# A change to a kernel

A Trainium2 kernel in raw Bass. Each change is traced through the code before it is run; then its result is given, and at the end why.

## The inputs

From the reference program:

~~~python
kernel_name = 'mk_pixart_seq_d4_seqx_r4_32abc5'
~~~

The reference program's inputs, by name, type and shape:

~~~text
x: float32 [16, 256, 256]
cond_1024: float32 [16, 256]
ctx_1024: float32 [16, 77, 256]
mask_BxS2_bf1: bool [16, 77]
mask_SxS_bk0: bool [256, 256]
L0_xcond_adaLN_W: float32 [256, 2304]
L0_xcond_adaLN_b: float32 [2304]
L0_xcond_norm1_w: float32 [256]
L0_xcond_qkv_W: float32 [256, 768]
L0_xcond_attn_out_W: float32 [256, 256]
L0_xcond_normc_w: float32 [256]
L0_xcond_cq_W: float32 [256, 256]
L0_xcond_ck_W: float32 [256, 256]
L0_xcond_cv_W: float32 [256, 256]
L0_xcond_co_W: float32 [256, 256]
L0_xcond_norm2_w: float32 [256]
L0_xcond_mlp_W1: float32 [256, 1024]
L0_xcond_mlp_b1: float32 [1024]
L0_xcond_mlp_W2: float32 [1024, 256]
L0_xcond_mlp_b2: float32 [256]
L1_xcond_Wq: float32 [256, 256]
L1_xcond_bq: float32 [256]
L1_xcond_Wkv: float32 [256, 512]
L1_xcond_bkv: float32 [512]
L1_xcond_Wp: float32 [256, 256]
L1_xcond_bp: float32 [256]
L1_xcond_Wss_q: float32 [256, 512]
L1_xcond_bss_q: float32 [512]
L1_xcond_Wss_kv: float32 [256, 512]
L1_xcond_bss_kv: float32 [512]
L2_xcond_W_mod: float32 [256, 1536]
L2_xcond_b_mod: float32 [1536]
L2_xcond_W_qkv: float32 [256, 768]
L2_xcond_b_qkv: float32 [768]
L2_xcond_W_proj: float32 [256, 256]
L2_xcond_b_proj: float32 [256]
L2_xcond_W_qc: float32 [256, 256]
L2_xcond_b_qc: float32 [256]
L2_xcond_W_kvc: float32 [256, 512]
L2_xcond_b_kvc: float32 [512]
L2_xcond_W_cproj: float32 [256, 256]
L2_xcond_b_cproj: float32 [256]
L2_xcond_W_mlp1: float32 [256, 1024]
L2_xcond_b_mlp1: float32 [1024]
L2_xcond_W_mlp2: float32 [1024, 256]
L2_xcond_b_mlp2: float32 [256]
L3_xcond_ln1_w: float32 [512, 256]
L3_xcond_ln1_b: float32 [512]
L3_xcond_ln2_w: float32 [512, 256]
L3_xcond_ln2_b: float32 [512]
L3_xcond_ln3_w: float32 [512, 256]
L3_xcond_ln3_b: float32 [512]
L3_xcond_qkv_w: float32 [768, 256]
L3_xcond_sa_out_w: float32 [256, 256]
L3_xcond_q_w: float32 [256, 256]
L3_xcond_k_w: float32 [256, 256]
L3_xcond_v_w: float32 [256, 256]
L3_xcond_ca_out_w: float32 [256, 256]
L3_xcond_ffn_w1: float32 [1024, 256]
L3_xcond_ffn_b1: float32 [1024]
L3_xcond_ffn_w2: float32 [256, 1024]
L3_xcond_ffn_b2: float32 [256]
~~~

## The kernel

This version passes the check below. Parts that the changes do not touch are left out, as marked.

~~~python
from contextlib import ExitStack
import concourse.bass as bass
from concourse import mybir
F32 = mybir.dt.float32
F32R = mybir.dt.float32r
BF16 = mybir.dt.bfloat16
U8 = mybir.dt.uint8
ALU = mybir.AluOpType
ACT = mybir.ActivationFunctionType
AX_X = mybir.AxisListType.X
P = 128
B, S, D = 16, 256, 256
H, HD = 16, 16
CTX = 77
CTXP = CTX + 1
FF = 4 * D
TC = S // P
FC = D // P
FFC = FF // P
PAIRS = H // 2
SCALE = HD ** -0.5
MASKED = 2.0 ** 120
VW = 32
VC = HD + 1
HG = P // VW
NG = H // HG
HALVES = 2
PER_HALF = NG // HALVES
SLOTS = 6
# ... lines 30 to 35 left out
QUERIES = 4
# ... lines 37 to 75 stand in the diff
HOP = {"pe": 0.29, "act": 0.21, "dve": 0.14, "pool": 0.12, "sp": 0.1}
TABLE = 1.28
ISSUE = {"ldw": 2.5, "zq": 0.63, "lh": 1.26, "ll": 0.63, "sd": 0.63}
TILES = {"S": "rows", "ST": "rows", "W": "columns"}
# ... lines 80 to 82 left out
    whole, mask, context = blk.whole, 1 if blk.mask else 0, not blk.whole and j == 1
# ... lines 84 to 114 left out
    def __init__(self, job, k, blk, name, j, eng, after, fill):
        self.job, self.li, self.seq, self.slot = job, job // B, job % B, job % SLOTS
        self.k, self.blk, self.name, self.j, self.eng, self.fill = k, blk, name, j, eng, fill
        self.after = [a for a in after if a is not None]
        self.before, self.cost = [], cost(blk, name, j)
        self.takes, self.gives = rings_of(blk, name, j)
        self.buf = self.n = None
        self.prior, self.got, self.times = {}, {}, {}
def rings_of(blk, name, j):
    takes, gives = (), ()
# ... lines 125 to 152 left out
    if name == "ldx":
        takes += ("x_in",)
# ... lines 155 to 160 stand in the diff
    if name == "W" and j == NG - 1:
        gives += ("own",) if blk.whole else ("cross",)
    if name == "pv":
        takes, gives = takes + ("back",), gives + ("gen",)
# ... lines 165 to 173 left out
class Program:
    def __init__(self):
        self.step, self.steps, self.ends, self.weights = {}, [], {}, {}
        for job in range(len(LAYERS) * B):
            self.job_steps(job)
        for st in self.steps:
            for a in st.after:
                a.before.append(st)
        for st in reversed(self.steps):
            st.rank = st.cost + HOP[st.eng] + max([b.rank for b in st.before if b.job == st.job], default=0.0)
        self.run()
    def add(self, job, k, blk, name, j, eng, after, fill=None):
        st = Step(job, k, blk, name, j, eng, after, fill)
        self.step[job, k, name, j] = st
# ... lines 188 to 208 stand in the diff
            ln = add("ln", 0, "dve", [last, left])
            nx = add("nx", 0, "dve", [add("rs", 0, "pool", [ln])])
            xT = add("xT", 0, "pe", [nx])
            xe = add("xe", 0, "act", [xT], xT)
            xb = add("xb", 0, "pool", [nx, ready, gate, None if k else kept]) if blk.out_bias else None
# ... lines 214 to 226 stand in the diff
            up = add("up", j, "pe", [xe, ready])
            ups.append(add("ge", j, "act", [up], up))
        for c in range(TC):
# ... lines 230 to 236 stand in the diff
            low = add("lo", j, "dve", [high], None if blk.rope else fill)
            none = add("zq", j, "sp", [xe]) if j == 0 else None
            return [add("lh", j, "sp", [add("ph", j, "act", [high]), none]), add("ll", j, "sp", [add("pw", j, "sp", [low]), none])]
        if blk.whole:
            qkv = add("qkv", 0, "pe", [xe, ready])
            queries = high_and_low(0, qkv)
            qkv = add("qkv", 1, "pe", [xe, ready, qkv])
            keys = high_and_low(1, qkv)
# ... lines 245 to 260 stand in the diff
        for u in range(blk.uses):
            rows = add("S", u, "pe", queries + keys)
# ... lines 263 to 280 left out
        for h in range(HALVES if blk.whole else 1):
            atT = add("atT", h, "pe", divided[h:h + 1] if blk.whole else divided)
            joined.append(add("ae", h, "act", [atT], atT))
        out = add("out", 0, "pe", joined)
# ... lines 285 to 295 stand in the diff
        table, now, events, left = None, 0.0, [], len(self.steps)
        for st in self.steps:
# ... lines 298 to 312 left out
            was, self.tiles = self.tiles, TILES.get(st.name, "whole")
# ... lines 314 to 324 left out
        while left:
            started = False
            for eng in ENGINES:
                if busy[eng] > now + 1e-9:
                    continue
# ... lines 330 to 336 stand in the diff
                if st.name in loads:
# ... lines 338 to 389 left out
        for order in self.order.values():
            seen = {}
            for st in order:
                for key in ((st.name, st.slot, st.j), (st.name, st.slot), st.name, (st.name, "rope", st.blk.rope),
                            (st.name, st.slot, "way", st.j, st.blk.whole or st.j == 0)):
                    seen[key] = seen.get(key, 0) + 1
                st.nth_part, st.nth, st.nth_all = seen[st.name, st.slot, st.j], seen[st.name, st.slot], seen[st.name]
                st.nth_rope = seen[st.name, "rope", st.blk.rope]
                st.nth_way = seen[st.name, st.slot, "way", st.j, st.blk.whole or st.j == 0]
def chunks_of(blk, h):
    return [h] if blk.whole else list(range(FC))
def column(n):
    return n % (PAIRS // FC) * FC + n // (PAIRS // FC)
def dit_stack(nc, a):
    plan = Program()
    step = plan.step
    keep = ExitStack()
    with keep:
        def sb(name, shape, dt=F32, stack=keep):
            return stack.enter_context(nc.sbuf_tensor(name, shape, dt))
        def sem(name):
            return keep.enter_context(nc.semaphore(name))
        def per_slot(name, shape, dt=F32):
            return [sb(f"{name}{s}", shape, dt) for s in range(SLOTS)]
# ... lines 414 to 416 left out
        gen = [keep.enter_context(nc.psum_tensor(f"gen{b}", [P, 512], F32)) for b in range(GEN)]
# ... lines 418 to 422 left out
        b_qk = sb("b_qk", [P, 6, FC])
        mod_all = sb("mod_all", [P, B, N_MOD * 2 * FC])
        maskq = sb("maskq", [P, 2, TC * S], BF16)
        maskk = sb("maskk", [P, 2, TC * S], BF16)
# ... lines 427 to 429 left out
        x_dram = nc.dram_tensor("x_scratch", (B, S, D), F32, kind="Internal").ap()
        parts_dram = nc.dram_tensor("parts_scratch", (SLOTS, 3, P, 2, FC * S), F32, kind="Internal").ap()
# ... lines 432 to 453 left out
        adaln_loaded = {key: sem(f"adaln_loaded_{key}") for key in ("L0", "L1q", "L1kv", "L2", "L3a", "L3b", "L3c")}
# ... lines 455 to 467 left out
        with ExitStack() as pro:
# ... lines 469 to 471 left out
            ada = {"L0": sb("ada0", [P, FC, 9 * D], F32, pro), "L1q": sb("ada1q", [P, FC, 2 * D], F32, pro),
                   "L1kv": sb("ada1kv", [P, FC, 2 * D], F32, pro), "L2": sb("ada2", [P, FC, 6 * D], F32, pro),
                   "L3a": sb("ada3a", [P, FC, 2 * D], F32, pro), "L3b": sb("ada3b", [P, FC, 2 * D], F32, pro),
                   "L3c": sb("ada3c", [P, FC, 2 * D], F32, pro)}
# ... lines 476 to 479 left out
            gates = sb("gates", [B, N_GATE * D], F32, pro)
# ... lines 481 to 507 left out
            with nc.Block() as block:
# ... lines 509 to 591 left out
                def _(pe):
# ... lines 593 to 611 left out
                    for g, (key, col, silu) in enumerate(gate_src):
                        c = siluT if silu else condT
                        out = banks[g // 2][0:B, g % 2 * D:g % 2 * D + D]
                        for kc in range(FC):
                            pe.matmul(out, c[:, kc, :], ada[key][:, kc, col:col + D], start=kc == 0, stop=False)
# ... lines 617 to 626 stand in the diff
        gate = [sb(f"gate{i}", [P, D]) for i in range(GATES)]
        xhat = per_slot("xhat", [P, TC, D])
# ... lines 629 to 639 stand in the diff
        rstd = per_slot("rstd", [P, TC])
        c_stats = per_slot("c_stats", [CTX, 6])
        c_mean_var = per_slot("c_mean_var", [CTX, 2])
        c_var_eps = per_slot("c_var_eps", [CTX, 1])
# ... lines 644 to 647 left out
# ... lines 648 to 670 stand in the diff
        x_stored = slot_sems("x_stored")
        var_ready, rstd_ready, xhat_ready = (sem(n) for n in ("var_ready", "rstd_ready", "xhat_ready"))
        c_var_ready, c_rstd_ready, chat_ready = (sem(n) for n in ("c_var_ready", "c_rstd_ready", "chat_ready"))
        max_turned, hi_done, lo_done = (sem(n) for n in ("max_turned", "hi_done", "lo_done"))
        high_stored, low_stored, parts_placed = ([slot_sems(f"{n}{way}_") for way in range(3)]
                                                 for n in ("high_stored", "low_stored", "parts_placed"))
# ... lines 677 to 680 left out
        gen_full = [sem(f"gen_full{b}") for b in range(GEN)]
        gen_moved = [sem(f"gen_moved{b}") for b in range(GEN)]
        score_full = [sem(f"score_full{b}") for b in range(SCORES)]
        max_done = [sem(f"max_done{b}") for b in range(SCORES)]
# ... lines 685 to 707 stand in the diff
            return gen_full[fill.buf], fill.nf + 1
        def moved(fill):
            return gen_moved[fill.buf], fill.n + 1
        def score_filled(fill):
            return score_full[fill.buf], fill.nf + 1
# ... lines 713 to 719 stand in the diff
        def stored(job):
# ... lines 721 to 730 left out
        def queries_of(st):
# ... lines 732 to 737 stand in the diff
            return rows_ready[st.j][st.slot], 16 * st.nth_part
        def width(st):
            return FC * CTXP if way(st) == 2 else FC * S
        def wait_parts(eng, st):
            eng.wait_ge(*stored_high(of(st, "ph", st.j)))
            eng.wait_ge(*stored_low(of(st, "pw", st.j)))
        def way(st):
            return st.j if st.blk.whole or st.j == 0 else 2
# ... lines 746 to 751 left out
        def stored_low(pw):
            return low_stored[way(pw)][pw.slot], 16 * pw.nth_way
# ... lines 754 to 760 stand in the diff
            return key_columns(t) if way(st) == 2 else t[:, :].rearrange("p (c k) -> p c k", c=FC)
        with nc.Block() as block:
            @block.sync
            def _(sp):
                def load_x(st):
# ... lines 766 to 771 left out
                    if st.li:
                        sp.wait_ge(*stored(st.job - B))
                    src = x_dram if st.li else a["x"]
                    sp.dma_start(x_in[buf][:, :, :], src[st.seq].rearrange("(c p) d -> p c d", p=P)).then_inc(x_loaded[buf], 16)
                def load_context(st):
                    buf, freed = st.got["ctx_in"], st.prior["ctx_in"]
                    if freed is not None:
# ... lines 779 to 785 stand in the diff
                    sp.dma_start(gate[buf][:, :], src).then_inc(gate_loaded[buf], 16)
                def store_low(st):
                    n = width(st)
                    sp.wait_ge(*lo_finished(of(st, "lo", st.j)))
                    sp.dma_start(parts_dram[st.slot, way(st), :, 1, 0:n], parts_of(st).bitcast(F32)[:, 1, 0:n]).then_inc(low_stored[way(st)][st.slot], 16)
                def rows_of(st):
                    stack = (lambda: queries_of(st), lambda: k_self[own(st)], lambda: k_cross[cross_of(st)])[way(st)]()
# ... lines 793 to 822 left out
                def store_x(st):
                    s = st.slot
                    sp.wait_ge(*moved(ends_in(st.job)))
                    dst = a["out"] if st.li == len(LAYERS) - 1 else x_dram
                    sp.dma_start(dst[st.seq].rearrange("(c p) d -> p c d", p=P), x[s][:, :, :]).then_inc(x_stored[s], 16)
                def load_weights(st):
# ... lines 829 to 836 stand in the diff
                    elif st.name == "ldc":
# ... lines 838 to 854 left out
                for s in range(SLOTS):
                    sp.wait_ge(x_stored[s], 16 * len(range(s, len(LAYERS) * B, SLOTS)))
            @block.tensor
            def _(pe):
# ... lines 859 to 867 stand in the diff
# ... lines 868 to 876 left out
                def project(out, xT, weight, cols):
                    for fc in range(FC):
                        mm = pe.matmul(out, xT[:, fc], weight[:, fc, cols], start=fc == 0, stop=fc == FC - 1)
                    return mm
# ... lines 881 to 898 left out
                def project_in(st):
                    s, blk, j = st.slot, st.blk, st.j
                    context = not blk.whole and j > 0
                    pe.wait_ge(*moved(of(st, "cT" if context else "xT")))
# ... lines 903 to 919 stand in the diff
                        for t in range(2):
                            rows, first = slice(64 * t, 64 * t + 64), 64 - 64 * half
# ... lines 922 to 1000 left out
                def transpose_output(st):
# ... lines 1002 to 1009 left out
                    mm.then_inc(gen_full[st.buf], 1)
                def project_out(st):
                    s, blk = st.slot, st.blk
                    for h in range(HALVES if blk.whole else 1):
# ... lines 1014 to 1020 stand in the diff
                    pe.wait_ge(*moved(of(st, "xT")))
                    wait_weights(st)
                    buf = fill(st)
# ... lines 1024 to 1030 stand in the diff
                    for j in range(FFC // 2):
# ... lines 1032 to 1038 stand in the diff
                        transpose_tokens(st)
# ... lines 1040 to 1060 left out
            def _(act):
# ... lines 1062 to 1070 left out
                        act.wait_ge(weighed, before.nth_all)
                def store_high(st):
                    n = width(st)
                    act.wait_ge(hi_done, of(st, "hi", st.j).nth_all)
# ... lines 1075 to 1081 stand in the diff
                for st in plan.order["act"]:
                    s, blk, j = st.slot, st.blk, st.j
                    if st.name == "xe":
# ... lines 1085 to 1090 left out
                        ins.then_inc(gen_moved[st.fill.buf], 1)
                    elif st.name == "ce":
# ... lines 1093 to 1101 stand in the diff
                        if blk.whole:
# ... lines 1103 to 1140 left out
                    elif st.name == "ae":
                        act.wait_ge(*filled(st.fill))
                        chunks = chunks_of(blk, j)
# ... lines 1144 to 1152 stand in the diff
                        fn = ACT.Gelu_apprx_tanh if blk.gelu == "tanh" else ACT.Gelu
# ... lines 1154 to 1157 left out
            def _(pool):
                n_gated, read = 0, None
                for st in plan.order["pool"]:
# ... lines 1161 to 1164 left out
                    elif st.name == "crs":
                        pool.wait_ge(c_var_ready, of(st, "cl").nth_all)
                        pool.tensor_tensor(c_rstd[s][:, :], c_var_eps[s][:, :], minus_half[0:CTX, 0:1], ALU.pow).then_inc(c_rstd_ready, 1)
                    elif st.name == "xb":
# ... lines 1169 to 1176 stand in the diff
                                pool.wait_ge(biased, read.nth_all)
                            n_gated, read = n_gated + 1, st
                            pool.tensor_tensor(gated_bias[:, :], add[:, :], gate[gate_of(st)][:, :], ALU.mult).then_inc(gated, 1)
# ... lines 1180 to 1183 left out
            def _(dve):
# ... lines 1185 to 1189 left out
                def statistics(st):
# ... lines 1191 to 1198 left out
                    dve.memset(pause[:, :], 0.0)
# ... lines 1200 to 1206 stand in the diff
                    for c in range(TC):
                        ins = dve.tensor_scalar(xhat[s][:, c, :], src[:, c, :], mean_var[s][:, c, 0:1], rstd[s][:, c:c + 1],
                                                ALU.subtract, ALU.mult)
                    ins.then_inc(xhat_ready, 1)
                def context_statistics(st):
                    s, ctx = st.slot, of(st, "ldc")
                    dve.wait_ge(*loaded_context(ctx))
# ... lines 1214 to 1220 stand in the diff
                    dve.tensor_scalar(ctx[:, :], ctx[:, :], c_mean_var[s][:, 0:1], c_rstd[s][:, 0:1],
                                      ALU.subtract, ALU.mult).then_inc(chat_ready, 1)
                def turn(st):
# ... lines 1224 to 1236 left out
                    link(dve.tensor_tensor(other, other, table(st, sinT), ALU.mult))
# ... lines 1238 to 1248 stand in the diff
                    dve.wait_ge(hi_done, of(st, "hi", j).nth_all)
# ... lines 1250 to 1259 left out
                    else:
# ... lines 1261 to 1273 stand in the diff
                            dve.wait_ge(weighed, before.nth_all)
                        dve.tensor_tensor(v_cross[cross_of(st)][:, :, 0:HD], src, vb, ALU.add).then_inc(gen_moved[st.fill.buf], 1)
                        return
# ... lines 1277 to 1283 stand in the diff
                    ins.then_inc(gen_moved[st.fill.buf], 1)
# ... lines 1285 to 1369 left out
    def get(name):
        return np.ascontiguousarray(inputs[name])
# ... lines 1372 to 1389 left out
    mask = np.asarray(inputs["mask_SxS_bk0"])
# ... lines 1391 to 1423 left out
~~~

## The check

Each version is built for the chip and then run in the instruction-level simulator with its race detector on. The run must end, and the outputs must be finite and agree with the reference within bounds. A version can fail by a data race, a semaphore race, a deadlock, NaN or inf, wrong values, a read of memory that it has not written, or a refusal by the build. The simulator fills memory that was never written with NaN and refuses most reads of bytes that still belong to an earlier tile.

## Change 1, to the kernel above

~~~diff
--- before.py
+++ after.py
@@ -37,39 +37,33 @@
 CROSS = 3
 GATES = 2
 OWN = 2
-MAXIMA = 3
+MAXIMA = 2
 X_IN = 2
 CTX_IN = 2
+CTX_T = 2
 class Block:
-    def __init__(self, kind, mod=None, rope=False, mask=False, gate=None, qkv_bias=False, out_bias=False,
-                 ctx=None, ctx_mod=None, gelu=None):
-        self.kind, self.mod, self.rope, self.mask, self.gate = kind, mod, rope, mask, gate
-        self.qkv_bias, self.out_bias, self.ctx, self.ctx_mod, self.gelu = qkv_bias, out_bias, ctx, ctx_mod, gelu
+    def __init__(self, of, kind, area, eps, mod=None, rope=None, mask=False, gate=None, qk_bias=None, out_bias=False,
+                 ctx=None, ctx_mod=None, gelu=None, behind=None):
+        self.of, self.kind, self.area, self.eps, self.behind = of, kind, area, eps, behind
+        self.mod, self.rope, self.mask, self.gate = mod, rope, mask, gate
+        self.qk_bias, self.out_bias, self.ctx, self.ctx_mod, self.gelu = qk_bias, out_bias, ctx, ctx_mod, gelu
+        self.qkv_bias = qk_bias is not None
         self.whole = kind == "self"
         self.uses = PAIRS if self.whole else PAIRS // 2
         self.per_group = 2 if self.whole else 1
-class Layer:
-    def __init__(self, name, eps, rope_period, mod0, mods, gate0, gates, blocks):
-        self.name, self.eps, self.rope_period, self.blocks = name, eps, rope_period, blocks
-        self.mod0, self.mods, self.gate0, self.gates = mod0, mods, gate0, gates
-        self.kinds = [b.kind for b in blocks]
 LAYERS = [
-    Layer("L0", 1e-5, P, 0, 3, 0, 3, [
-        Block("self", mod=0, rope=True, mask=True, gate=0),
-        Block("cross", mod=1, gate=1, mask=True, ctx="raw"),
-        Block("mlp", mod=2, gate=2, out_bias=True, gelu="tanh")]),
-    Layer("L1", 1e-5, None, 3, 2, None, 0, [
-        Block("cross", mod=0, qkv_bias=True, out_bias=True, ctx="norm", ctx_mod=1)]),
-    Layer("L2", 1e-6, None, 5, 2, 3, 2, [
-        Block("self", mod=0, qkv_bias=True, out_bias=True, gate=0),
-        Block("cross", qkv_bias=True, out_bias=True, ctx="norm"),
-        Block("mlp", mod=1, gate=1, out_bias=True, gelu="tanh")]),
-    Layer("L3", 1e-5, S, 7, 3, None, 0, [
-        Block("self", mod=0, rope=True),
-        Block("cross", mod=1, rope=True, ctx="raw"),
-        Block("mlp", mod=2, out_bias=True, gelu="erf")]),
+    [Block("L0", "self", "A", 1e-5, mod=0, rope=P, mask=True, gate=0),
+     Block("L0", "cross", "B", 1e-5, mod=1, gate=1, mask=True, ctx="raw"),
+     Block("L0", "mlp", "M", 1e-5, mod=2, gate=2, out_bias=True, gelu="tanh")],
+    [Block("L1", "cross", "C", 1e-5, mod=3, qk_bias=0, out_bias=True, ctx="norm", ctx_mod=4, behind=(0, 0)),
+     Block("L2", "self", "A", 1e-6, mod=5, qk_bias=2, out_bias=True, gate=3),
+     Block("L2", "cross", "B", 1e-6, qk_bias=4, out_bias=True, ctx="norm"),
+     Block("L2", "mlp", "M", 1e-6, mod=6, gate=4, out_bias=True, gelu="tanh")],
+    [Block("L3", "self", "C", 1e-5, mod=7, rope=S),
+     Block("L3", "cross", "A", 1e-5, mod=8, rope=S, ctx="raw"),
+     Block("L3", "mlp", "M", 1e-5, mod=9, out_bias=True, gelu="erf")],
 ]
-KINDS = ["self", "cross", "mlp"]
+AREAS = ["A", "B", "C", "M"]
 N_MOD = 10
 N_GATE = 5
 ENGINES = ("pe", "act", "dve", "pool", "sp")
@@ -155,6 +149,10 @@
     if name == "ldc":
         takes += ("ctx_in",)
     if name == "cT":
+        takes += ("ctxT",)
+    if name == "qkv" and j == 2 and not blk.whole:
+        gives += ("ctxT",)
+    if name == "cT":
         gives += ("ctx_in",)
     if name == "W" and j % PER_HALF == 0:
         takes += ("gen",)
@@ -188,21 +186,22 @@
         self.steps.append(st)
         return st
     def load_weights(self, li):
-        for k, blk in enumerate(LAYERS[li].blocks):
-            before = [i for i in range(li) if blk.kind in LAYERS[i].kinds]
-            users = [self.ends[before[-1] * B + seq, blk.kind] for seq in range(B)] if before else []
-            self.weights[li, blk.kind] = self.add(li * B, k, blk, "ldw", 0, "sp", users)
+        for k, blk in enumerate(LAYERS[li]):
+            before = blk.behind or max(((i, n) for i in range(li + 1) for n in range(len(LAYERS[i]))
+                                        if (i, n) < (li, k) and LAYERS[i][n].area == blk.area), default=None)
+            users = [self.ends[before[0] * B + seq, before[1]] for seq in range(B)] if before else []
+            self.weights[li, k] = self.add(li * B, k, blk, "ldw", 0, "sp", users)
     def job_steps(self, job):
         li, seq = job // B, job % B
-        layer, first = LAYERS[li], LAYERS[li].blocks[0]
+        layer, first = LAYERS[li], LAYERS[li][0]
         if seq == 0:
             self.load_weights(li)
         left = self.ends.get((job - SLOTS, "job"))
         kept = self.ends.get((job - SLOTS, "stx"))
-        last = self.add(job, 0, first, "ldx", 0, "sp", [self.ends.get((job - B, "stx"))])
+        last = early = self.add(job, 0, first, "ldx", 0, "sp", [self.ends.get((job - B, "stx"))])
         gate_free = left
-        for k, blk in enumerate(layer.blocks):
-            ready = self.weights[li, blk.kind]
+        for k, blk in enumerate(layer):
+            ready = self.weights[li, k]
             def add(name, j, eng, after, fill=None):
                 return self.add(job, k, blk, name, j, eng, after, fill)
             gate = add("ldg", 0, "sp", [gate_free]) if blk.gate is not None else None
@@ -214,13 +213,14 @@
             if blk.kind == "mlp":
                 last = self.mlp_steps(add, xe, xb, ready)
             else:
-                last = self.attention_steps(add, blk, job, xe, [xb, gate, None if k else kept], ready)
-            self.ends[job, blk.kind] = last
+                last = self.attention_steps(add, blk, job, xe, [xb, gate, None if k else kept], ready, early)
+            self.ends[job, k] = last
+            early = xe
             gate_free = last if gate else gate_free
             if k == 0:
                 (xb or last).gives += ("x_in",)
         self.ends[job, "job"] = last
-        self.ends[job, "stx"] = self.add(job, len(layer.blocks) - 1, blk, "stx", 0, "sp", [last])
+        self.ends[job, "stx"] = self.add(job, len(layer) - 1, blk, "stx", 0, "sp", [last])
     def mlp_steps(self, add, xe, xb, ready):
         ups, last = [], None
         for j in range(FFC // 2):
@@ -230,7 +230,7 @@
             down = add("down", c, "pe", ups)
             last = add("res", c, "dve", [down, xb, last], down)
         return last
-    def attention_steps(self, add, blk, job, xe, ready_x, ready):
+    def attention_steps(self, add, blk, job, xe, ready_x, ready, early):
         def high_and_low(j, fill):
             value = add("rt", j, "dve", [fill], fill) if blk.rope else None
             high = add("hi", j, "act", [value or fill])
@@ -245,16 +245,15 @@
             qkv = add("qkv", 2, "pe", [xe, ready, qkv])
             value = add("ve", 2, "dve" if blk.qkv_bias else "act", [qkv], qkv)
         else:
-            before = self.ends.get((job - SLOTS, "qkv2"))
-            ctx = add("ldc", 0, "sp", [])
+            ctx = add("ldc", 0, "sp", [early])
             if blk.ctx == "norm":
                 cl = add("cl", 0, "dve", [ctx])
                 ctx = add("cn", 0, "dve", [add("crs", 0, "pool", [cl])])
-            cT = add("cT", 0, "pe", [ctx, ready, before])
+            cT = add("cT", 0, "pe", [ctx, ready])
             ce = add("ce", 0, "act", [cT], cT)
             qkv = add("qkv", 1, "pe", [ce, ready])
             keys = high_and_low(1, qkv)
-            qkv = self.ends[job, "qkv2"] = add("qkv", 2, "pe", [ce, ready, qkv])
+            qkv = add("qkv", 2, "pe", [ce, ready, qkv])
             value = add("ve", 2, "dve" if blk.qkv_bias else "act", [qkv], qkv)
             queries = high_and_low(0, add("qkv", 0, "pe", [xe, ready]))
         n, maxima, exps = blk.uses // HALVES, [], []
@@ -285,11 +284,11 @@
         return add("res", 0, "dve", [out] + ready_x, out)
     def run(self):
         rings = {"gen": GEN, "score": SCORES, "back": BACKS, "hid": 1, "parts": PARTS, "turned": TURNED, "own": OWN,
-                 "max": MAXIMA, "queries": QUERIES, "cross": CROSS, "gates": GATES, "x_in": X_IN, "ctx_in": CTX_IN}
+                 "max": MAXIMA, "queries": QUERIES, "cross": CROSS, "gates": GATES, "x_in": X_IN, "ctx_in": CTX_IN, "ctxT": CTX_T}
         empty = {ring: [(b, None) for b in range(n)] for ring, n in rings.items()}
         probs, held, taken, signals, emptied, given = [(b, None) for b in range(PROBS)], {}, {}, {}, {}, {}
         owner, issued, halves = None, 0, []
-        busy, loads = {eng: 0.0 for eng in ENGINES}, {"ldx": 0, "ldc": 0}
+        busy, loads = {eng: 0.0 for eng in ENGINES}, {"ldx": 0}
         could = {eng: [] for eng in ENGINES}
         missing = {st: len(st.after) for st in self.steps}
         self.order, self.tiles = {eng: [] for eng in ENGINES}, "whole"
@@ -330,7 +329,7 @@
                 can = [st for st in could[eng] if startable(st)]
                 if not can:
                     continue
-                st = min(can, key=lambda st: (9 * st.job - st.rank - 2 * (eng == "pe" and TILES.get(st.name, "whole") == self.tiles), 0))
+                st = min(can, key=lambda st: (12 * st.job - st.rank - 4 * (eng == "pe" and TILES.get(st.name, "whole") == self.tiles), 0))
                 could[eng].remove(st)
                 self.order[eng].append(st)
                 started = True
@@ -617,10 +616,11 @@
                         mm = pe.matmul(out, ones16[:, :], gate_bias[:, g * D:g * D + D], start=False, stop=True)
                         if g % 2 or g == N_GATE - 1:
                             mm.then_inc(gate_sum_done, 1)
-        w = {"qkv": sb("w_qkv", [P, FC, 3 * D]), "so": sb("w_so", [P, FC, D]), "cq": sb("w_cq", [P, FC, D]),
-             "ckv": sb("w_ckv", [P, FC, 2 * D]), "co": sb("w_co", [P, FC, D]),
-             "w1": sb("w_w1", [P, FC, FF]), "w2": sb("w_w2", [P, FFC, D])}
-        bias = {key: sb(f"b_{key}", [P, D]) for key in ("qkv", "so", "ckv", "co", "b2")}
+        shapes = {"q": [P, FC, D], "kv": [P, FC, 2 * D], "out": [P, FC, D], "w1": [P, FC, FF], "w2": [P, FFC, D]}
+        w = {area: {part: sb(f"w_{part}{area}", shapes[part]) for part in (("w1", "w2") if area == "M" else ("q", "kv", "out"))}
+             for area in AREAS if area != "C"}
+        w["C"] = {"q": maskk[:, :, :].bitcast(F32), "kv": sb("w_kvC", shapes["kv"]), "out": maskq[:, :, :].bitcast(F32)}
+        bias = {key: sb(f"b_{key}", [P, D]) for key in ("qkv", "so", "ckv", "co", "b2", "ckv1", "co1")}
         b1 = sb("b_b1", [P, FFC])
         x_in = [sb(f"x_in{i}", [P, TC, D]) for i in range(X_IN)]
         x = per_slot("x", [P, TC, D])
@@ -629,11 +629,11 @@
         xnT = per_slot("xnT", [P, FC, S])
         at, delta, atT = xhat, xhat, xnT
         ctx_in = [sb(f"ctx_in{i}", [CTX, D]) for i in range(CTX_IN)]
-        ctxT = per_slot("ctxT", [P, FC, CTX])
+        ctxT = [sb(f"ctxT{i}", [P, FC, CTX]) for i in range(CTX_T)]
         q_stack = [sb(f"q_stack{i}", [P, PAIRS, S], F32R) for i in range(QUERIES)]
         maxT = [sb(f"maxT{i}", [4 * PAIRS, TC, P], F32R) for i in range(MAXIMA)]
         row_max = per_slot("row_max", [P, TC, H])
-        rsum = per_slot("rsum", [P, TC, H])
+        rsum = row_max
         stats = per_slot("stats", [P, TC, 6])
         mean_var = per_slot("mean_var", [P, TC, 2])
         var_eps = per_slot("var_eps", [P, TC])
@@ -648,23 +648,19 @@
         hT = sb("hT", [P, FFC, S])
         oT = [sb(f"oT{i}", [P, PER_HALF, S]) for i in range(BACKS)]
         probs = [sb(f"probs{b}", [P, 4, S]) for b in range(PROBS)]
-        weight_loads = [
-            {"qkv": ["L0_qkv"], "so": ["L0_so"], "cq": ["L0_cq"], "ckv": ["L0_ck", "L0_cv"], "co": ["L0_co"],
-             "w1": ["L0_w1"], "w2": ["L0_w2"]},
-            {"cq": ["L1_cq"], "ckv": ["L1_ckv"], "co": ["L1_co"]},
-            {"qkv": ["L2_qkv"], "so": ["L2_so"], "cq": ["L2_cq"], "ckv": ["L2_ckv"], "co": ["L2_co"],
-             "w1": ["L2_w1"], "w2": ["L2_w2"]},
-            {"qkv": ["L3_qkv"], "so": ["L3_so"], "cq": ["L3_cq"], "ckv": ["L3_ck", "L3_cv"], "co": ["L3_co"],
-             "w1": ["L3_w1"], "w2": ["L3_w2"]}]
-        bias_loads = [
-            {"b2": "L0_b2", "b1": "L0_b1"},
-            {"ckv": "L1_bkv", "co": "L1_bo"},
-            {"qkv": "L2_bqkv", "so": "L2_bso", "ckv": "L2_bkv", "co": "L2_bo", "b2": "L2_b2", "b1": "L2_b1"},
-            {"b2": "L3_b2", "b1": "L3_b1"}]
-        block_of = {"qkv": "self", "so": "self", "cq": "cross", "ckv": "cross", "co": "cross", "w1": "mlp", "w2": "mlp",
-                    "b2": "mlp", "b1": "mlp"}
-        out_bias = {"self": "so", "cross": "co", "mlp": "b2"}
-        w_loaded = {kind: sem(f"w_loaded_{kind}") for kind in KINDS}
+        weight_loads = {("L0", "self"): ["L0_qkv", "L0_so"], ("L0", "cross"): ["L0_cq", "L0_ck", "L0_cv", "L0_co"],
+                        ("L0", "mlp"): ["L0_w1", "L0_w2"],
+                        ("L1", "cross"): ["L1_cq", "L1_ckv", "L1_co"],
+                        ("L2", "self"): ["L2_qkv", "L2_so"], ("L2", "cross"): ["L2_cq", "L2_ckv", "L2_co"],
+                        ("L2", "mlp"): ["L2_w1", "L2_w2"],
+                        ("L3", "self"): ["L3_qkv", "L3_so"], ("L3", "cross"): ["L3_cq", "L3_ck", "L3_cv", "L3_co"],
+                        ("L3", "mlp"): ["L3_w1", "L3_w2"]}
+        bias_loads = {("L0", "mlp"): {"b2": "L0_b2", "b1": "L0_b1"},
+                      ("L1", "cross"): {"ckv": "L1_bkv", "co": "L1_bo"},
+                      ("L2", "self"): {"qkv": "L2_bqkv", "so": "L2_bso"}, ("L2", "cross"): {"ckv": "L2_bkv", "co": "L2_bo"},
+                      ("L2", "mlp"): {"b2": "L2_b2", "b1": "L2_b1"},
+                      ("L3", "mlp"): {"b2": "L3_b2", "b1": "L3_b1"}}
+        w_loaded = {area: sem(f"w_loaded_{area}") for area in AREAS}
         x_loaded = [sem(f"x_loaded{i}") for i in range(X_IN)]
         ctx_loaded = [sem(f"ctx_loaded{i}") for i in range(CTX_IN)]
         gate_loaded = [sem(f"gate_loaded{i}") for i in range(GATES)]
@@ -685,23 +681,38 @@
         exp_done = [sem(f"exp_done{b}") for b in range(SCORES)]
         weighed = sem("weighed")
         dve_link = sem("dve_link")
-        def weight_dmas(li, kind):
-            out = []
-            for key, names in weight_loads[li].items():
-                if block_of[key] == kind:
-                    width = w[key].shape[2] // len(names)
-                    for i, name in enumerate(names):
-                        out.append((w[key][:, :, i * width:(i + 1) * width], a[name].rearrange("(c p) n -> p c n", p=P)))
-            for key, name in bias_loads[li].items():
-                if block_of[key] == kind:
-                    if key == "b1":
-                        out.append((b1[:, :], a[name]))
-                    else:
-                        n = a[name].shape[0]
-                        out.append((bias[key][:, :], a[name][n - D:n].partition_broadcast(P)))
-            return out
-        loads_through = {kind: [16 * sum(len(weight_dmas(j, kind)) for j in range(li + 1)) for li in range(len(LAYERS))]
-                         for kind in KINDS}
+        def weight_dmas(blk):
+            out, tiles = [], w[blk.area]
+            names = weight_loads[blk.of, blk.kind]
+            wide = [a[name].rearrange("(c p) n -> p c n", p=P) for name in names]
+            if blk.kind == "mlp":
+                out += [(tiles["w1"], wide[0]), (tiles["w2"], wide[1])]
+            elif blk.whole:
+                out += [(tiles["q"], wide[0][:, :, 0:D]), (tiles["kv"], wide[0][:, :, D:3 * D]), (tiles["out"], wide[1])]
+            else:
+                out.append((tiles["q"], wide[0]))
+                width = 2 * D // (len(names) - 2)
+                for i, src in enumerate(wide[1:-1]):
+                    out.append((tiles["kv"][:, :, i * width:(i + 1) * width], src))
+                out.append((tiles["out"], wide[-1]))
+            for key, name in bias_loads.get((blk.of, blk.kind), {}).items():
+                if key == "b1":
+                    out.append((b1, a[name]))
+                else:
+                    n = a[name].shape[0]
+                    out.append((bias_tile(blk, key), a[name][n - D:n].partition_broadcast(P)))
+            return [(dst[:, :] if len(dst.shape) == 2 else dst[:, :, :], src) for dst, src in out]
+        def bias_tile(blk, key):
+            return bias[key + "1" if blk.of == "L1" else key]
+        def out_bias_of(blk):
+            return bias_tile(blk, {"self": "so", "cross": "co", "mlp": "b2"}[blk.kind])
+        counted, loads_through = dict.fromkeys(AREAS, 0), {}
+        for blocks in LAYERS:
+            for blk in blocks:
+                counted[blk.area] += 16 * len(weight_dmas(blk))
+                loads_through[blk] = counted[blk.area]
+        def weights_loaded(blk):
+            return w_loaded[blk.area], loads_through[blk]
         def of(st, name, j=0):
             return step[st.job, st.k, name, j]
         def filled(fill):
@@ -713,7 +724,7 @@
         def x_of(st):
             return x_in[of(st, "ldx").got["x_in"]] if st.k == 0 else x[st.slot]
         def x_step(st):
-            blk = LAYERS[st.li].blocks[st.k - 1]
+            blk = LAYERS[st.li][st.k - 1]
             return step[st.job, st.k - 1, "down", TC - 1] if blk.kind == "mlp" else step[st.job, st.k - 1, "out", 0]
         def ends_in(job):
             return plan.ends[job, "job"].fill
@@ -732,6 +743,8 @@
             return q_stack[of(st, "zq").got["queries"]]
         def cross_of(st):
             return of(st, "qkv", 1).got["cross"]
+        def context_of(st):
+            return of(st, "cT").got["ctxT"]
         def own(st):
             return of(st, "qkv", 1).got["own"]
         def rows_placed(st):
@@ -754,7 +767,7 @@
         def placed(low):
             return parts_placed[way(low)][low.slot], 16 * (3 if low.j else 4) * low.nth_way
         def qk_bias_of(st):
-            return b_qk[:, (0 if st.li == 1 else 2 if st.blk.whole else 4) + st.j, :]
+            return b_qk[:, st.blk.qk_bias + st.j, :]
         def key_columns(t):
             return t[:, 0:FC * CTXP].rearrange("p (c k) -> p c k", c=FC)[:, :, 0:CTX]
         def by_chunk(st, t):
@@ -779,7 +792,7 @@
                         sp.wait_ge(*filled(freed))
                     sp.dma_start(ctx_in[buf][:, :], a["ctx"][st.seq]).then_inc(ctx_loaded[buf], 16)
                 def load_gate(st):
-                    buf, at_col = st.got["gates"], (LAYERS[st.li].gate0 + st.blk.gate) * D
+                    buf, at_col = st.got["gates"], st.blk.gate * D
                     if st.prior["gates"] is not None:
                         sp.wait_ge(*moved(st.prior["gates"].fill))
                     src = gates_dram[st.seq, at_col:at_col + D].partition_broadcast(P)
@@ -829,8 +842,8 @@
                     if st.after:
                         done = max(st.after, key=lambda res: res.nth_all)
                         sp.wait_ge(*moved(done.fill))
-                    for dst, src in weight_dmas(st.li, st.blk.kind):
-                        sp.dma_start(dst, src).then_inc(w_loaded[st.blk.kind], 16)
+                    for dst, src in weight_dmas(st.blk):
+                        sp.dma_start(dst, src).then_inc(w_loaded[st.blk.area], 16)
                 for st in plan.order["sp"]:
                     if st.name == "ldx":
                         load_x(st)
@@ -859,9 +872,9 @@
                 pe.wait_ge(init_done, 1)
                 loaded = {}
                 def wait_weights(st):
-                    if loaded.get(st.blk.kind) != st.li:
-                        loaded[st.blk.kind] = st.li
-                        pe.wait_ge(w_loaded[st.blk.kind], loads_through[st.blk.kind][st.li])
+                    if loaded.get(st.blk.area) != st.blk:
+                        loaded[st.blk.area] = st.blk
+                        pe.wait_ge(*weights_loaded(st.blk))
                 def fill(st):
                     if st.n:
                         pe.wait_ge(gen_moved[st.buf], st.n)
@@ -903,17 +916,16 @@
                     wait_weights(st)
                     buf = fill(st)
                     if j < 2:
-                        weight, at_col = (w["qkv"], j * D) if blk.whole else (w["ckv"], 0) if context else (w["cq"], 0)
-                        xT, out = ctxT[s] if context else xnT[s], by_chunk(st, buf)
+                        weight, xT, out = w[blk.area]["kv" if j else "q"], ctxT[context_of(st)] if context else xnT[s], by_chunk(st, buf)
                         for c in range(FC):
-                            cols = slice(at_col + c * P, at_col + c * P + P)
+                            cols = slice(c * P, c * P + P)
                             for fc in range(FC):
                                 mm = pe.matmul(out[:, c, :], weight[:, fc, cols], xT[:, fc, :], start=fc == 0, stop=fc == FC - 1)
                     elif context:
-                        mm = project(buf[0:CTX, 0:D], ctxT[s], w["ckv"], slice(D, 2 * D))
+                        mm = project(buf[0:CTX, 0:D], ctxT[context_of(st)], w[blk.area]["kv"], slice(D, 2 * D))
                     else:
                         for c in range(TC):
-                            mm = project(buf[:, c * D:c * D + D], xnT[s][:, :, c * P:c * P + P], w["qkv"], slice(2 * D, 3 * D))
+                            mm = project(buf[:, c * D:c * D + D], xnT[s][:, :, c * P:c * P + P], w[blk.area]["kv"], slice(D, 2 * D))
                     mm.then_inc(gen_full[st.buf], 1)
                 def add_mask(buf, mask):
                     for half in range(2):
@@ -1014,7 +1026,7 @@
                         pe.wait_ge(*moved(of(st, "atT", h)))
                     buf = fill(st)
                     for c in range(TC):
-                        mm = project(buf[:, c * D:c * D + D], atT[s][:, :, c * P:c * P + P], w["so" if blk.whole else "co"], slice(0, D))
+                        mm = project(buf[:, c * D:c * D + D], atT[s][:, :, c * P:c * P + P], w[blk.area]["out"], slice(0, D))
                     mm.then_inc(gen_full[st.buf], 1)
                 def mlp_up(st):
                     s, j = st.slot, st.j
@@ -1024,7 +1036,7 @@
                     for i in range(2):
                         col = (2 * j + i) * P
                         for fc in range(FC):
-                            mm = pe.matmul(buf[:, i * S:i * S + S], w["w1"][:, fc, col:col + P], xnT[s][:, fc, :],
+                            mm = pe.matmul(buf[:, i * S:i * S + S], w["M"]["w1"][:, fc, col:col + P], xnT[s][:, fc, :],
                                            start=fc == 0, stop=fc == FC - 1)
                     mm.then_inc(gen_full[st.buf], 1)
                 def mlp_down(st):
@@ -1032,7 +1044,7 @@
                         pe.wait_ge(*moved(of(st, "up", j)))
                     buf, c = fill(st), st.j
                     for j in range(FFC):
-                        mm = pe.matmul(buf[:, 0:D], hT[:, j, c * P:c * P + P], w["w2"][:, j, :], start=j == 0, stop=j == FFC - 1)
+                        mm = pe.matmul(buf[:, 0:D], hT[:, j, c * P:c * P + P], w["M"]["w2"][:, j, :], start=j == 0, stop=j == FFC - 1)
                     mm.then_inc(gen_full[st.buf], 1)
                 for st in plan.order["pe"]:
                     if st.name == "xT":
@@ -1075,7 +1087,7 @@
                     act.dma_start(parts_dram[st.slot, way(st), :, 0, 0:n], parts_of(st).bitcast(F32)[:, 0, 0:n]).then_inc(high_stored[way(st)][st.slot], 16)
                 def modulated(st, out, buf, pair, width, stride):
                     for fc in range(FC):
-                        col = (LAYERS[st.li].mod0 + pair) * 2 * FC + fc
+                        col = pair * 2 * FC + fc
                         ins = act.activation(out[:, fc, :], buf[:, fc * stride:fc * stride + width], ACT.Identity,
                                              bias=mod_all[:, st.seq, col + FC:col + FC + 1], scale=mod_all[:, st.seq, col:col + 1])
                     return ins
@@ -1093,9 +1105,9 @@
                         act.wait_ge(*filled(st.fill))
                         buf = gen[st.fill.buf]
                         if blk.ctx_mod is not None:
-                            ins = modulated(st, ctxT[s], buf, blk.ctx_mod, CTX, P)
+                            ins = modulated(st, ctxT[context_of(st)], buf, blk.ctx_mod, CTX, P)
                         else:
-                            ins = act.copy(ctxT[s][:, :, :], buf[:, 0:FC * P].rearrange("p (f t) -> p f t", f=FC)[:, :, 0:CTX])
+                            ins = act.copy(ctxT[context_of(st)][:, :, :], buf[:, 0:FC * P].rearrange("p (f t) -> p f t", f=FC)[:, :, 0:CTX])
                         ins.then_inc(gen_moved[st.fill.buf], 1)
                     elif st.name == "ve":
                         act.wait_ge(*filled(st.fill))
@@ -1144,9 +1156,9 @@
                         src = gen[st.fill.buf][:, 0:len(chunks) * S].rearrange("p (f t) -> p f t", t=S)
                         act.copy(atT[s][:, chunks[0]:chunks[-1] + 1, :], src).then_inc(gen_moved[st.fill.buf], 1)
                     elif st.name == "ge":
-                        if loaded[0] != st.li:
-                            loaded[0] = st.li
-                            act.wait_ge(w_loaded["mlp"], loads_through["mlp"][st.li])
+                        if loaded[0] != blk:
+                            loaded[0] = blk
+                            act.wait_ge(*weights_loaded(blk))
                         if st.prior.get("hid") is not None:
                             act.wait_ge(*filled(st.prior["hid"]))
                         act.wait_ge(*filled(st.fill))
@@ -1169,8 +1181,8 @@
                         pool.wait_ge(xhat_ready, of(st, "nx").nth_all)
                         if st.k == 0 and st.job >= SLOTS:
                             pool.wait_ge(*stored(st.job - SLOTS))
-                        pool.wait_ge(w_loaded[blk.kind], loads_through[blk.kind][st.li])
-                        add = bias[out_bias[blk.kind]]
+                        pool.wait_ge(*weights_loaded(blk))
+                        add = out_bias_of(blk)
                         if blk.gate is not None:
                             pool.wait_ge(*loaded_gate(st))
                             if read is not None:
@@ -1200,7 +1212,7 @@
                     for c in range(TC):
                         ins = dve.bn_aggr(mean_var[s][:, c, :], stats[s][:, c, :])
                     link(ins)
-                    dve.tensor_scalar(var_eps[s][:, :], mean_var[s][:, :, 1], LAYERS[st.li].eps, None, ALU.add).then_inc(var_ready, 1)
+                    dve.tensor_scalar(var_eps[s][:, :], mean_var[s][:, :, 1], st.blk.eps, None, ALU.add).then_inc(var_ready, 1)
                 def normalise(st):
                     s, src = st.slot, x_of(st)
                     dve.wait_ge(rstd_ready, of(st, "rs").nth_all)
@@ -1214,7 +1226,7 @@
                     link(dve.bn_stats(c_stats[s][:, :], ctx_in[ctx.got["ctx_in"]][:, :]))
                     dve.memset(pause[:, :], 0.0)
                     link(dve.bn_aggr(c_mean_var[s][:, :], c_stats[s][:, :]))
-                    dve.tensor_scalar(c_var_eps[s][:, :], c_mean_var[s][:, 1:2], LAYERS[st.li].eps, None, ALU.add).then_inc(c_var_ready, 1)
+                    dve.tensor_scalar(c_var_eps[s][:, :], c_mean_var[s][:, 1:2], st.blk.eps, None, ALU.add).then_inc(c_var_ready, 1)
                 def context_normalise(st):
                     s, ctx = st.slot, ctx_in[of(st, "ldc").got["ctx_in"]]
                     dve.wait_ge(c_rstd_ready, of(st, "crs").nth_all)
@@ -1238,11 +1250,11 @@
                     dve.wait_ge(*moved(fill))
                     dve.tensor_tensor(value, value, other, ALU.add).then_inc(rotated, 1)
                 def by_period(st, t):
-                    return key_columns(t) if way(st) == 2 else t[:, :].rearrange("p (r k) -> p r k", k=LAYERS[st.li].rope_period)
+                    return key_columns(t) if way(st) == 2 else t[:, :].rearrange("p (r k) -> p r k", k=st.blk.rope)
                 def table(st, t):
                     if way(st) == 2:
                         return t[:, 0:CTX].unsqueeze(1).to_broadcast([P, FC, CTX])
-                    period = LAYERS[st.li].rope_period
+                    period = st.blk.rope
                     return t[:, 0:period].unsqueeze(1).to_broadcast([P, FC * S // period, period])
                 def low_part(st):
                     s, j, high, low = st.slot, st.j, by_chunk(st, parts_of(st)[:, 0, :]).bitcast(F32), by_chunk(st, parts_of(st)[:, 1, :])
@@ -1261,13 +1273,13 @@
                         ins = dve.tensor_tensor(low, bank, high, ALU.subtract)
                     ins.then_inc(gen_moved[st.fill.buf], 1)
                 def wait_bias(st):
-                    dve.wait_ge(w_loaded[st.blk.kind], loads_through[st.blk.kind][st.li])
+                    dve.wait_ge(*weights_loaded(st.blk))
                 def values(st):
                     s = st.slot
                     dve.wait_ge(*filled(st.fill))
                     wait_bias(st)
                     if not st.blk.whole:
-                        vb = bias["ckv"][0:CTX, :].rearrange("p (h d) -> p h d", d=HD)
+                        vb = bias_tile(st.blk, "ckv")[0:CTX, :].rearrange("p (h d) -> p h d", d=HD)
                         src = gen[st.fill.buf][0:CTX, 0:D].rearrange("p (h d) -> p h d", d=HD)
                         before = of(st, "qkv", 1).prior["cross"]
                         if before is not None:
@@ -1277,7 +1289,7 @@
                     before = of(st, "qkv", 1).prior["own"]
                     if before is not None:
                         dve.wait_ge(weighed, before.nth_all)
-                    vb = bias["qkv"][:, :].rearrange("p (h d) -> p h d", d=HD)
+                    vb = bias_tile(st.blk, "qkv")[:, :].rearrange("p (h d) -> p h d", d=HD)
                     for c in range(TC):
                         src = gen[st.fill.buf][:, c * D:c * D + D].rearrange("p (h d) -> p h d", d=HD)
                         ins = dve.tensor_tensor(v_self[own(st)][:, c, :, 0:HD], src, vb, ALU.add)
~~~

### Trace

1. Hunks in order.
- MAXIMA goes 3→2; a new ring CTX_T=2.
- `Block` now carries `of`, `area`, `eps` and `behind`. LAYERS goes from four layers to three, with L1 and L2 in one job of four blocks.
- `cT` takes ring "ctxT" and `qkv` j=2 of a cross block gives it.
- `load_weights` and `ends` are keyed by block index and area.
- `ldc` is placed after `early`; the `before` edge into `cT` goes; "ldc" leaves `loads`; the priority weights change.
- Weights are held per area; area C keeps q in `maskk` and out in `maskq`. Bias tiles `ckv1` and `co1` are new.
- ctxT is a ring of 2; `rsum = row_max`.
- DMA lists, load counts, gate columns, modulation columns, bias rows, eps and rope come from the block.

2. Indices first.
- Modulation was `mod0 + pair`: L0 0,1,2; L1 3 and context 4; L2 5,6; L3 7,8,9. The new literals are the same, and `col = pair * 2 * FC + fc` drops only the base.
- Gates: L0 0..2 and L2 3+0, 3+1. Now 0,1,2,3,4, with `at_col = st.blk.gate * D`.
- `b_qk` rows: L1 0+j, L2 self 2+j, L2 cross 4+j; now `qk_bias` 0, 2, 4.
- Eps 1e-6 stays on the three L2 blocks only.
- Rope periods P and S go to the blocks that had them.

3. Shapes of the aliased weights. `maskk` is [128, 2, 512] BF16, 2048 bytes per partition. `bitcast(F32)` gives [128, 2, 256], which is [P, FC, D] for q and for out. `weight[:, fc, cols]` with `cols = slice(c*P, c*P+P)` stays inside 256 columns. For kv, j=1 reads columns 0..255 and j=2 reads `slice(D, 2 * D)`. The whole-block load puts `wide[0][:, :, D:3 * D]` into kv, so K is at 0 and V at 256. That matches the old qkv columns 256 and 512. L0 and L3 cross have four names, so width = 512 // 2 = 256 each for ck and cv; L1 and L2 cross have three, width 512. All right.

4. Can the L1 weights land on masks still being read? Area C's first load has `behind=(0, 0)`, so `users` is the `res` of L0 self for jobs 0..15. SP waits `moved(done.fill)` for the one with the largest `nth_all`. DVE is a strict FIFO and each res follows its job's scores, so all mask reads by self blocks have finished. L0 cross also has `mask=True`. Whether its score steps read `maskq`/`maskk` stands in left-out lines. The mask input visible in the printed kernel lines is `mask_SxS_bk0`, of self-attention form, and `behind` names exactly the self block. No printed line shows a cross read, so this remains an open risk, not a finding. L3 self, the other C user, has no mask.

5. Reload order of the other areas. A: L0 self, L2 self behind (0,0), L3 cross behind (1,1). B: L0 cross, L2 cross behind (0,1). C: L3 self behind (1,0). M: (0,2), (1,3), (2,2). For L1, `blk.behind` is a nonempty tuple, so it is taken. Every end is a `res` on DVE. The bias tiles: L1 and L2 cross can be resident together, and `bias_tile` sends L1 to `ckv1`/`co1`, both allocated. `so` and `qkv` belong to L2 only.

6. Counts. `loads_through[blk]` adds 16 per DMA in LAYERS order per area, which is also the load order. L0 self is now q, kv, out: 3 DMAs, 48. L2 self adds 3+2, to 128. L3 cross adds q, ck, cv, out, to 192. A later load starts only after all users of the earlier one ended, so no wait can be met by another load's increments. `loaded.get(area) != st.blk` compares objects, and a single current block per area is enough.

7. ctxT ring. `ce` writes `ctxT[context_of(st)]` after `filled(st.fill)`, the increment of `cT`. The ring places `cT` in the PE order after the `qkv` 2 that gave the buffer. The Trainium skill's TensorE page states that matmuls complete in program order, so the old readers are done. `qkv` 1 and 2 wait on `moved(of(st, "cT"))`. Both read the same index as the writer.

8. Two cross blocks in one job share `c_stats[s]`, `c_mean_var[s]` and `parts_dram[slot, 2]`. Does k=2 overtake k=0? Its `ldc` follows `xe` of k=1, which follows the `res` of k=0. No.

9. Does job n+6, k=0 (same slot) collide with job n, k=2? Its `ldc` follows only `ldx(n+6)`, and neither `left` nor the removed `before` holds it. `ldx(n+6)` needs an x_in buffer. With X_IN=2 and loads in job order, that is the one job n+4 gives at `xb`, after `ln(n+4)`, which waits on job n-2 being finished. So job n-2 is done while job n may still run. Job n's k=2 `ldc` was startable from `xe` of k=1, about a third into the job. With six jobs spread evenly, job n is then about two thirds through. At the boundary, job 22 needs job 14 finished; job 16 started when 10 finished, four steps of spacing earlier, so it is past its k=1 `xe`. An interleaving is possible only if the plan bunches jobs strongly. No printed wait forbids it: a residual risk of a race.

10. Could the rings lock? L1 `ldc` of jobs 16 and 17 can hold both ctx_in buffers until area C loads; that needs only L0 self of jobs to 15, which takes no ctx_in. L3 cross `cT`, which gives the ctx_in buffer back, waits for area A, hence L1 cross of job 31; `ldc(31)` is startable at `ldx(31)`, well before `xe(33)`. Cross buffers held early by a cross block that follows a self block wait for that self block, which needs none of them. No cycle found.

11. `rsum = row_max`. rsum is [P, TC, H], same shape. Its sums come after `W`, which follows the exponentials, which follow `maxT`, made from row_max. If one `maxT` covers the block (32 rows, TC, P), all maxima are consumed before the first sum. The lines that write rsum are left out; nothing printed contradicts this.

12. Space: weights +4096, biases +2048, ctxT −4·616 = −2464, rsum −768, maxT −1024. Net of these +1888 bytes per partition; the total cannot be formed.

13. Tail: job count 48 serves `x_stored`, `a["out"]` at li=2, and x_dram between layers. L1's `res` writes `x[slot]`, and `x_of` for k=1 reads it. `x_step` for k=1 takes "out" 0 of the cross block, right.

14. Weighing: no certain fault was met. The riskiest new access is the L1 weight DMA onto the masks, closed for self blocks by `behind=(0, 0)` with `sp.wait_ge(*moved(done.fill))`. Next is the early context work of job n+6, kept apart only by the plan. The forecast is a pass.

Verdict before the run: it passes the check (chance of passing: 70 in 100).

### Result

The version failed with a data race.

~~~text
RaceCondition: Single-core race (core 0)
WRITE(parts_scratch) without proper synchronization with prior op READ(parts_scratch) that updates parts_placed2_4 to 176, but this WRITE only waited on parts_placed2_4 >= 144. Both are SDMA packets (numbered per (queue, engine) ring, over the whole run, in the order their producers registered them): prior is packets on HWDGE queue of SP (qSPDynamicHW) engines 0,1,2,3,4,5,6,7,8,9,10,11,12,13,14,15 (#632 on engine 0); current is packets on HWDGE queue of Activation (qActDynamicHW) engines 0,1,2,3,4,5,6,7,8,9,10,11,12,13,14,15 (#86 on engine 0): different DMA queues, and nothing but a waited sem [cut]
Prior Instruction I-1509 :  SP DMACopy out=[dt.float32@k_cross1_set+1872:[[2496, 32], [156, 4], [1, 156]]] in=[dt.float32@parts_scratch_set+1835008:[[1024, 32], [32768, 4], [1, 156]]] queue=qSPDynamicHW mode=Copy oob_is_err=True cce_op=AluOpType.bypass single_packet=False ant_dge_precooked=False  update:S[parts_placed2_4]+=16
Current Instruction I-27854 : ACT DMACopy wait:S[hi_done]>=87 out=[dt.float32@parts_scratch_set+1835008:[[1024, 128], [1, 156]]] in=[dt.float32@parts0_set:[[1024, 128], [1, 156]]] queue=qActDynamicHW mode=Copy oob_is_err=True cce_op=AluOpType.bypass single_packet=False ant_dge_precooked=True  update:S[high_stored2_4]+=16
~~~

## Trying a fix

Step 9 found it: `parts_placed2_4` is way 2, slot 4; 176 falls inside its fourth pass, 144 ends the third. Likely job 22 `k=0` stores high parts over job 16 `k=2` unread ones. `ldc` needs the slot's previous placement both planned and awaited.

~~~diff
--- before.py
+++ after.py
@@ -246,5 +246,5 @@
             value = add("ve", 2, "dve" if blk.qkv_bias else "act", [qkv], qkv)
         else:
-            ctx = add("ldc", 0, "sp", [early])
+            ctx = add("ldc", 0, "sp", [early] + self.ends.get(("placed", job % SLOTS), []))
             if blk.ctx == "norm":
                 cl = add("cl", 0, "dve", [ctx])
@@ -254,4 +254,5 @@
             qkv = add("qkv", 1, "pe", [ce, ready])
             keys = high_and_low(1, qkv)
+            self.ends["placed", job % SLOTS] = keys
             qkv = add("qkv", 2, "pe", [ce, ready, qkv])
             value = add("ve", 2, "dve" if blk.qkv_bias else "act", [qkv], qkv)
@@ -791,4 +792,7 @@
                     if freed is not None:
                         sp.wait_ge(*filled(freed))
+                    for low in st.after:
+                        if low.name == "ll":
+                            sp.wait_ge(*placed(low))
                     sp.dma_start(ctx_in[buf][:, :], a["ctx"][st.seq]).then_inc(ctx_loaded[buf], 16)
                 def load_gate(st):
~~~

The context load now follows `lh` and `ll` of the slot's previous cross block, and SP waits for their full count. Statistics, scratch stores and later increments all descend from that load, so `c_stats` is covered too. The wait is only on DMAs already issued, so it cannot deadlock, and no memory is added. The risks are a reordered plan, left-out lines and a later fault in the third layer that this one hid. Chance of passing: 72 in 100.

The patched version failed with a data race.

~~~text
RaceCondition: Single-core race (core 0)
READ(parts1) without proper synchronization with prior op WRITE(parts1) which is DVE instruction #3523, but this READ is only synchronized with DVE instructions through #3522. The current op is SDMA packets on HWDGE queue of SP (qSPDynamicHW) engines 0,1,2,3,4,5,6,7,8,9,10,11,12,13,14,15 (#1103 on engine 0).
Prior Instruction I-38731 : DVE TensorTensor wait:S[hi_done]>=158 out=[dt.float32r@parts1_set+512:[[1024, 128], [1, 512]]] in=[dt.float32@turned0_set:[[512, 128], [1, 512]], dt.float32@parts1_set:[[1024, 128], [1, 512]]] op=AluOpType.subtract  update:S[lo_done]++1
[cut]
~~~

### A second try, on top of the first

The first fault is gone and a second that it hid now shows. DVE instruction #3523 writes the low half of `parts1` from `turned0`, a rotated block, and raises `lo_done`; an SP store reads `parts1` after waiting only through #3522. The message is cut there. `nth_rope` counts `lo` steps under `st.blk.rope`. That was True for every rotated block, but change 1 made it `P` in L0 and `S` in L3, so the count restarts at 1 in L3, while `lo_done` already holds 32 from L0 self. The body of `lo_finished` is left out; likely it waits for `lo_done` at `nth_rope`, which is then met at once. The repair has to supply one count for all rotated blocks. Both the key and its lookup need the truth value; the period itself must stay in `rope`.

~~~diff
--- before.py
+++ after.py
@@ -391,9 +391,9 @@
             seen = {}
             for st in order:
-                for key in ((st.name, st.slot, st.j), (st.name, st.slot), st.name, (st.name, "rope", st.blk.rope),
+                for key in ((st.name, st.slot, st.j), (st.name, st.slot), st.name, (st.name, "rope", bool(st.blk.rope)),
                             (st.name, st.slot, "way", st.j, st.blk.whole or st.j == 0)):
                     seen[key] = seen.get(key, 0) + 1
                 st.nth_part, st.nth, st.nth_all = seen[st.name, st.slot, st.j], seen[st.name, st.slot], seen[st.name]
-                st.nth_rope = seen[st.name, "rope", st.blk.rope]
+                st.nth_rope = seen[st.name, "rope", bool(st.blk.rope)]
                 st.nth_way = seen[st.name, st.slot, "way", st.j, st.blk.whole or st.j == 0]
 def chunks_of(blk, h):
~~~

With `bool(st.blk.rope)` the first L3 `lo` counts 33, so its store waits for its own subtraction; blocks without rotation keep one shared key as before. Neither plan nor memory changes, and the first repair stays. A count that is too high would deadlock, but each rotated `lo` raises `lo_done` once. What remains is the rest of the third layer, not yet run to its end, and uses of `rope` in left-out lines. Chance of passing: 85 in 100.

The patched version passed the check.

The run confirms that both races are gone together; it was not run on a chip. It bears out the guess at the left-out body of `lo_finished`. That job 22 writes over job 16's parts stays likely, not shown. The patch cures both faults and keeps the merge. The context load itself now waits for the slot's previous placement, so that overlap is given up.

## Why change 1 failed

The rule comes from the Trainium skill's DMA page: only a full completion semaphore orders a DMA behind what an earlier one read or wrote on another queue. A chip could load the later block's keys into `k_cross`. In the passing kernel, where a job had one cross block, the scheduled order likely gave the ACT queue a transitive wait.

The second rule: a wait for one step's increment of a shared counter must count every increment that can come before it. The old boolean key gave one series for all rotated blocks; a key that holds the period splits it.

The trace in hindsight. Step 9 reached the first place and wrote "No printed wait forbids it: a residual risk of a race", then excused it with "With six jobs spread evenly", a spacing never derived. The printed `ctx = add("ldc", 0, "sp", [early])` and a `store_high` without any `parts_placed` wait were enough to rank it first. Step 14 called it "kept apart only by the plan" and still forecast a pass.

Step 8 is thinly argued: it answers "No" from "Its `ldc` follows `xe` of k=1", but that is a plan edge, while `load_context` showed only `sp.wait_ge(*filled(freed))`. The answer itself likely holds. The edge puts the k=2 projection behind the k=0 score matmuls in the PE order, those matmuls need the placed rows, and the k=2 store follows that projection. In the patched version `load_context` also waits for that placement.

Step 2 passed the rope periods without following them into the counting key `(st.name, "rope", st.blk.rope)`, whose value had been True for every rope block. The run after the first try met the race that this causes. Asking of each changed field where else it is read would have found the key in the printed lines.

To carry over. When jobs are merged so that a slot's DRAM scratch is reused by more blocks, find the wait, or the chain of waits and of one engine's own order, that puts each new store after the previous block's read-back DMAs. A place in the planned order without such a chain, or an assumed even spacing of jobs, does not order them. When a flag becomes a value, look up every place that uses it as a key or a count.
